# Attention phase: deeper ring of exponentiated score tiles, value matmuls issued in pairs of key tiles, and waits on the previous phase's stores

A Trainium2 kernel in raw Bass, reviewed for correctness before it was run.

## The reference

~~~python
import numpy as np
import jax
import jax.numpy as jnp
def _softmax(x, axis=-1):
    return jax.nn.softmax(x, axis=axis)
def _gelu(x):
    return jax.nn.gelu(x, approximate=True)
def _silu(x):
    return jax.nn.silu(x)
def _sigmoid(x):
    return jax.nn.sigmoid(x)
def _layernorm(x, axis=-1, eps=1e-05):
    m = jnp.mean(x, axis=axis, keepdims=True)
    v = jnp.var(x, axis=axis, keepdims=True)
    return (x - m) / jnp.sqrt(v + eps)
def _scatter_add(tgt, idx, src, axis=0):
    return tgt.at[idx].add(src)
def _segment_sum(src, seg, n):
    return jax.ops.segment_sum(src, seg, n)
kernel_name = 'mk_seq_postln_d1_jaxref_r4_e3fa3f'
def setup_inputs(seed: int=0):
    np.random.seed(seed)
    _w = jnp.asarray
    def _L0_attn_setup():
        import jax, jax.numpy as jnp
        import numpy as np
        B, L, C = (2, 512, 256)
        H, POS = (8, 16)
        D = C // H
        MAXS = 32
        S = MAXS + 1
        MAX_FREQ, MIN_FREQ = (16.0, 1.0)
        SCALE = POS ** (-0.5)
        key = jax.random.key(seed)
        ks = jax.random.split(key, 12)
        def w(k, shape, s=0.02):
            return jax.random.normal(k, shape, dtype=jnp.float32) * s
        return {'x': jax.random.normal(ks[0], (B, L, C), dtype=jnp.float32), 'w_wave': w(ks[1], (C, 3 * H)), 'b_wave': w(ks[2], (3 * H,)), 'w_query': w(ks[3], (C, H * POS)), 'b_query': w(ks[4], (H * POS,)), 'key_weight': w(ks[5], (POS,)), 'w_se1': w(ks[6], (C, C // 4)), 'b_se1': w(ks[7], (C // 4,)), 'w_se2': w(ks[8], (C // 4, C)), 'b_se2': w(ks[9], (C,)), 'w_out': w(ks[10], (C, C))}
    _L0_attn_in = _L0_attn_setup()
    def _L0_ffn_setup():
        import jax, jax.numpy as jnp
        import numpy as np
        B, N, D, H, E = (4, 256, 256, 16, 8)
        DK = D // H
        HID = 4 * D
        EPS = 1e-05
        def _layernorm(x, w, b):
            m = jnp.mean(x, axis=-1, keepdims=True)
            v = jnp.mean(jnp.square(x - m), axis=-1, keepdims=True)
            return (x - m) * jax.lax.rsqrt(v + EPS) * w + b
        def _msa(x, w_qkv, w_proj):
            b, n, d = x.shape
            qkv = (x @ w_qkv).reshape(b, n, 3, H, DK)
            q = qkv[:, :, 0].transpose(0, 2, 1, 3)
            k = qkv[:, :, 1].transpose(0, 2, 1, 3)
            v = qkv[:, :, 2].transpose(0, 2, 1, 3)
            attn = jnp.einsum('bhnd,bhmd->bhnm', q, k) * (1.0 / np.sqrt(DK))
            attn = jax.nn.softmax(attn, axis=-1)
            y = jnp.einsum('bhnm,bhmd->bhnd', attn, v)
            y = y.transpose(0, 2, 1, 3).reshape(b, n, d)
            return y @ w_proj
        def _moe_mlp(x, gate_w, gate_b, w1, w2):
            b, n, d = x.shape
            xf = x.reshape(b * n, d)
            logits = xf @ gate_w + gate_b
            one_hot = jax.nn.one_hot(jnp.argmax(logits, axis=-1), E, dtype=xf.dtype)
            h = jax.nn.gelu(jnp.einsum('td,edh->teh', xf, w1), approximate=True)
            y = jnp.einsum('teh,ehd->ted', h, w2)
            out = jnp.einsum('te,ted->td', one_hot, y)
            return out.reshape(b, n, d)
        key = jax.random.key(seed)
        ks = jax.random.split(key, 8)
        s = 0.02
        return {'x': jax.random.normal(ks[0], (B, N, D), jnp.float32), 'ln1_w': jnp.ones((D,), jnp.float32), 'ln1_b': jnp.zeros((D,), jnp.float32), 'w_qkv': jax.random.normal(ks[1], (D, 3 * D), jnp.float32) * s, 'w_proj': jax.random.normal(ks[2], (D, D), jnp.float32) * s, 'ln2_w': jnp.ones((D,), jnp.float32), 'ln2_b': jnp.zeros((D,), jnp.float32), 'gate_w': jax.random.normal(ks[3], (D, E), jnp.float32) * s, 'gate_b': jnp.zeros((E,), jnp.float32), 'w1': jax.random.normal(ks[4], (E, D, HID), jnp.float32) * s, 'w2': jax.random.normal(ks[5], (E, HID, D), jnp.float32) * s}
    _L0_ffn_in = _L0_ffn_setup()
    _d = {'L0_attn_x': _L0_attn_in['x'], 'L0_attn_w_wave': _L0_attn_in['w_wave'], 'L0_attn_b_wave': _L0_attn_in['b_wave'], 'L0_attn_w_query': _L0_attn_in['w_query'], 'L0_attn_b_query': _L0_attn_in['b_query'], 'L0_attn_key_weight': _L0_attn_in['key_weight'], 'L0_attn_w_se1': _L0_attn_in['w_se1'], 'L0_attn_b_se1': _L0_attn_in['b_se1'], 'L0_attn_w_se2': _L0_attn_in['w_se2'], 'L0_attn_b_se2': _L0_attn_in['b_se2'], 'L0_attn_w_out': _L0_attn_in['w_out'], 'L0_ffn_ln1_w': _L0_ffn_in['ln1_w'], 'L0_ffn_ln1_b': _L0_ffn_in['ln1_b'], 'L0_ffn_w_qkv': _L0_ffn_in['w_qkv'], 'L0_ffn_w_proj': _L0_ffn_in['w_proj'], 'L0_ffn_ln2_w': _L0_ffn_in['ln2_w'], 'L0_ffn_ln2_b': _L0_ffn_in['ln2_b'], 'L0_ffn_gate_w': _L0_ffn_in['gate_w'], 'L0_ffn_gate_b': _L0_ffn_in['gate_b'], 'L0_ffn_w1': _L0_ffn_in['w1'], 'L0_ffn_w2': _L0_ffn_in['w2']}
    _x0 = _d['L0_attn_x']
    _d['L0_attn_x'] = jax.random.normal(jax.random.fold_in(jax.random.key(seed), 1), (4, 1024, 256), dtype=_x0.dtype)
    del _x0
    return _d
def reference(L0_attn_x, L0_attn_w_wave, L0_attn_b_wave, L0_attn_w_query, L0_attn_b_query, L0_attn_key_weight, L0_attn_w_se1, L0_attn_b_se1, L0_attn_w_se2, L0_attn_b_se2, L0_attn_w_out, L0_ffn_ln1_w, L0_ffn_ln1_b, L0_ffn_w_qkv, L0_ffn_w_proj, L0_ffn_ln2_w, L0_ffn_ln2_b, L0_ffn_gate_w, L0_ffn_gate_b, L0_ffn_w1, L0_ffn_w2):
    def _L0_attn_ref(x, w_wave, b_wave, w_query, b_query, key_weight, w_se1, b_se1, w_se2, b_se2, w_out):
        import jax, jax.numpy as jnp
        import numpy as np
        B, L, C = (2, 512, 256)
        H, POS = (8, 16)
        D = C // H
        MAXS = 32
        S = MAXS + 1
        MAX_FREQ, MIN_FREQ = (16.0, 1.0)
        SCALE = POS ** (-0.5)
        b, l, c = x.shape
        stride_grid = jnp.arange(-MAXS // 2, MAXS // 2 + 1, dtype=x.dtype)
        wp = jax.nn.silu(x @ w_wave + b_wave).reshape(b, l, 3, H)
        freq = jax.nn.sigmoid(wp[:, :, 0, :]) * (MAX_FREQ - MIN_FREQ) + MIN_FREQ
        phase = jnp.tanh(wp[:, :, 1, :]) * MAX_FREQ
        decay = jax.nn.sigmoid(wp[:, :, 2, :]) * 9.5 + 0.5
        freq_avg = freq.mean(-1)
        phase_avg = phase.mean(-1)
        decay_avg = decay.mean(-1)
        q = jax.nn.silu(x @ w_query + b_query).reshape(b, l, H, POS)
        centers = jnp.arange(l, dtype=x.dtype)
        sample_pos = centers[None, :, None] + stride_grid[None, None, :] * freq_avg[..., None] + phase_avg[..., None]
        valid = (sample_pos >= 0) & (sample_pos < l)
        idx = jnp.clip(sample_pos.astype(jnp.int32), 0, l - 1)
        values = jnp.take_along_axis(x[:, :, None, :], idx[:, :, :, None], axis=1)
        values = values.reshape(b, l, S, H, D).transpose(0, 1, 3, 2, 4)
        rel = jnp.abs(stride_grid)[None, None, None, :] * freq_avg[:, :, None, None]
        qk = jnp.einsum('blhd,d->blh', q, key_weight)
        scores = qk[..., None] * rel * SCALE
        env = jnp.exp(-rel / jnp.clip(decay_avg, 0.1, None)[:, :, None, None])
        mask = valid[:, :, None, :]
        scores = jnp.where(mask, scores, -jnp.inf)
        attn = jax.nn.softmax(scores, axis=-1) * env * mask.astype(x.dtype)
        attn = attn / (attn.sum(-1, keepdims=True) + 1e-08)
        out = jnp.einsum('blhsd,blhs->blhd', values, attn).reshape(b, l, c)
        se = jax.nn.sigmoid(jax.nn.silu(out @ w_se1 + b_se1) @ w_se2 + b_se2)
        out = out * se
        out = jax.nn.silu(out @ w_out)
        return out
    def _L0_ffn_ref(x, ln1_w, ln1_b, w_qkv, w_proj, ln2_w, ln2_b, gate_w, gate_b, w1, w2):
        import jax, jax.numpy as jnp
        import numpy as np
        B, N, D, H, E = (4, 256, 256, 16, 8)
        DK = D // H
        HID = 4 * D
        EPS = 1e-05
        def _layernorm(x, w, b):
            m = jnp.mean(x, axis=-1, keepdims=True)
            v = jnp.mean(jnp.square(x - m), axis=-1, keepdims=True)
            return (x - m) * jax.lax.rsqrt(v + EPS) * w + b
        def _msa(x, w_qkv, w_proj):
            b, n, d = x.shape
            qkv = (x @ w_qkv).reshape(b, n, 3, H, DK)
            q = qkv[:, :, 0].transpose(0, 2, 1, 3)
            k = qkv[:, :, 1].transpose(0, 2, 1, 3)
            v = qkv[:, :, 2].transpose(0, 2, 1, 3)
            attn = jnp.einsum('bhnd,bhmd->bhnm', q, k) * (1.0 / np.sqrt(DK))
            attn = jax.nn.softmax(attn, axis=-1)
            y = jnp.einsum('bhnm,bhmd->bhnd', attn, v)
            y = y.transpose(0, 2, 1, 3).reshape(b, n, d)
            return y @ w_proj
        def _moe_mlp(x, gate_w, gate_b, w1, w2):
            b, n, d = x.shape
            xf = x.reshape(b * n, d)
            logits = xf @ gate_w + gate_b
            one_hot = jax.nn.one_hot(jnp.argmax(logits, axis=-1), E, dtype=xf.dtype)
            h = jax.nn.gelu(jnp.einsum('td,edh->teh', xf, w1), approximate=True)
            y = jnp.einsum('teh,ehd->ted', h, w2)
            out = jnp.einsum('te,ted->td', one_hot, y)
            return out.reshape(b, n, d)
        x = x + _msa(_layernorm(x, ln1_w, ln1_b), w_qkv, w_proj)
        x = x + _moe_mlp(_layernorm(x, ln2_w, ln2_b), gate_w, gate_b, w1, w2)
        return x
    x = L0_attn_x
    x = _layernorm(x + _L0_attn_ref(x, L0_attn_w_wave, L0_attn_b_wave, L0_attn_w_query, L0_attn_b_query, L0_attn_key_weight, L0_attn_w_se1, L0_attn_b_se1, L0_attn_w_se2, L0_attn_b_se2, L0_attn_w_out), axis=-1)
    x = _layernorm(x + _L0_ffn_ref(x, L0_ffn_ln1_w, L0_ffn_ln1_b, L0_ffn_w_qkv, L0_ffn_w_proj, L0_ffn_ln2_w, L0_ffn_ln2_b, L0_ffn_gate_w, L0_ffn_gate_b, L0_ffn_w1, L0_ffn_w2), axis=-1)
    return x
_drawn_inputs = setup_inputs
def setup_inputs(seed=0):
    import zlib
    import numpy as np
    out = dict(_drawn_inputs(seed))
    spreads = {'L0_ffn_ln1_w': (1.0, 0.6),
     'L0_ffn_ln1_b': (0.0, 0.8),
     'L0_ffn_ln2_w': (1.0, 0.6),
     'L0_ffn_ln2_b': (0.0, 2.0),
     'L0_ffn_gate_b': (0.0, 0.75)}
    factors = {'L0_attn_b_wave': 4.817,
     'L0_attn_w_query': 8.0,
     'L0_attn_b_query': 21.73,
     'L0_attn_key_weight': 8.0,
     'L0_attn_w_se1': 8.0,
     'L0_attn_b_se1': 53.975,
     'L0_attn_w_se2': 8.0,
     'L0_attn_b_se2': 42.81,
     'L0_ffn_w_qkv': 6.678,
     'L0_ffn_w_proj': 7.295,
     'L0_ffn_gate_w': 3.828,
     'L0_ffn_w1': 3.577,
     'L0_ffn_w2': 3.571}
    for name, (base, spread) in spreads.items():
        noise = np.random.default_rng([zlib.crc32(name.encode()), seed]).standard_normal(out[name].shape)
        drawn = base * np.exp(spread * noise) if base else spread * noise
        out[name] = jnp.asarray(drawn.astype(out[name].dtype))
    for name, factor in factors.items():
        out[name] = (out[name] * factor).astype(out[name].dtype)
    return out
~~~

## The kernel before

This version passed the check below.

Parts that the change does not touch are left out, as marked.

~~~python
import concourse.bass as bass
from concourse import mybir
from contextlib import ExitStack
F32 = mybir.dt.float32
BF16 = mybir.dt.bfloat16
I32 = mybir.dt.int32
U16 = mybir.dt.uint16
ALU = mybir.AluOpType
ACT = mybir.ActivationFunctionType
AX = mybir.AxisListType
P = 128
B, L, C = 4, 1024, 256
TOKENS = B * L
TILES = TOKENS // P
BT = L // P
KC = C // P
WH, POS, REACH = 8, 16, 16
WINDOWS = 17 * P + 4 * 2 * 16
WD = C // WH
STEPS = 2 * REACH + 1
NW = 3 * WH + WH * POS
SE = C // 4
H, DK = 16, 16
E, HID = 8, 1024
MT = TILES + E - 1
REGION = TOKENS + P
ROW = 2 * C + 4
EPS = 1e-5
# ... lines 29 to 40 left out
def build(nc, io, dr):
    with ExitStack() as top:
        sems = {}
        def sem(name):
            assert name not in sems
            sems[name] = top.enter_context(nc.semaphore(name))
            return sems[name]
        def sb(ctx, name, shape, dt=F32):
            return ctx.enter_context(nc.sbuf_tensor(name, shape, dt))
        def ps(ctx, name, shape, dt=F32):
            return ctx.enter_context(nc.psum_tensor(name, shape, dt))
# ... lines 52 to 91 left out
class Grid:
    NK = REACH + 1
    FAR = 100
    EDGE = 16
    OUTSIDE = -1.0e6
    LANES = WH * TILES
    PORTIONS = [range(0, 1), range(1, 2), range(2, B)]
    LOCATED, RANGED, SPACED = 1, 2, 3
    EVENTS = 3
    SPOTS = 3
# ... lines 102 to 188 left out
def project_waves(nc, sem, sb, ps, io, ident, identb, grid):
# ... lines 190 to 205 left out
    MADE = 9
    WARMING, WAITING = 9, 7
# ... lines 208 to 384 left out
def wave_sampling(nc, sem, sb, ps, io, dr, ident, identb, par, A, grid, gates, later, later_in, opening):
    MAGIC = 1.5 * 2.0 ** 23
    NEAR, EDGE = 2, Grid.EDGE
    G = 4
    QUAD = WH // 2
# ... lines 390 to 395 left out
    WTOT = sum(width[0])
    assert WTOT == sum(width[1]) == WINDOWS
    slots = [[(j, r) for j in range(BT) for r in range(G) if j in near(g, r)] for g in range(2)]
    NS = len(slots[0])
    assert NS == len(slots[1])
    HEADS = QUAD * NS + G
    CH = 7
    NCH = 3
    UCH = NCH * (1 + WH)
    WMAX = max(map(max, width))
    RING = 3
    KSTEPS, KSTEP0 = 3, 6
    FULL0, FREE0, READY0, MM0, OUT0, ROUNDED0 = 2 * UCH, RING, WH * G, 2, 2, 2
    XLOADS = 16 * (1 + 2 * WH)
# ... lines 410 to 415 left out
    with ExitStack() as ctx:
        AT = [sb(ctx, f"ws_AT{q}", [P, HEADS, P]) for q in range(2)]
        KB = [opening.steps, sb(ctx, "ws_steps", [P, WTOT], BF16)]
        HB = sb(ctx, "ws_hit", [P, WTOT], BF16)
        HT = [opening.hits, sb(ctx, "ws_hitT", [P, NS + G, P], BF16)]
        AE = [sb(ctx, f"ws_AE{q}", [P, G, QUAD, 2, EDGE]) for q in range(2)]
        HE = sb(ctx, "ws_hitE", [P, G, QUAD, 2, EDGE], BF16)
# ... lines 423 to 439 left out
        NK, LANES = Grid.NK, Grid.LANES
        hold = AT[0][:].rearrange("p s l -> p (s l)")
        P_, X = (hold[:, i * LANES * NK:(i + 1) * LANES * NK].rearrange("p (u k b n) -> p u k b n", u=2, k=NK, b=B // 2) for i in range(2))
# ... lines 443 to 445 left out
        POWERS, SUMS = 5, 3
        COPIED, NEAREST, DECAYED, LOGGED = 1, 2, 3, 2 * POWERS + 1
        TURNED, SUMMED = 1, 2 * SUMS + 2
        PORTIONS = len(Grid.PORTIONS)
        NORMAL = PORTIONS * Grid.EVENTS + 3
        def weighed(u):
            return PORTIONS * Grid.EVENTS + 1 + u
        def power(u, e):
            return u * POWERS + e
        def exped(b):
            return power(b // 2, DECAYED + 1 + b % 2)
        def argued(b):
# ... lines 458 to 464 left out
        with nc.Block() as block, nc.allow_non_contiguous_dma(reason="per-channel vectors"):
# ... lines 466 to 525 left out
            def _(a):
# ... lines 527 to 552 left out
                def unit(n, g, first, last):
                    for h in range(WH):
                        exps(n, g, h)
                        if h == 1 and not first:
                            drain(n - 1, 0)
                        if h == 5 and not first:
                            drain(n - 1, 1)
                        if not last:
# ... lines 561 to 565 left out
                def nearest(u):
# ... lines 567 to 569 left out
                    a.wait_ge(ranges, grid.event(u + 1, grid.SPACED))
                    nc.scalar.activation(P_[:, u, 0, :, :], am[:, b, 1, :], ACT.Exp, scale=-1.0).then_inc(powers, 1)
                    nc.scalar.activation(env[:, t, :], grid.reach[:, t, :], ACT.Exp, scale=-1.0).then_inc(powers, 1)
                def normal_exps(b):
                    a.wait_ge(sums, argued(b))
                    nc.scalar.activation(P_[:, b // 2, 1:NK, b % 2, :],
                                         pA[b % RING][:].rearrange("p (k n) -> p k n", k=REACH), ACT.Exp).then_inc(powers, 1)
                PLACE, LOCATE = (1, 3, 4, 6), (0, 0, 2, 3)
                nearest(0)
# ... lines 579 to 610 left out
            def _(dve):
# ... lines 612 to 615 left out
                def steps(n, g, r, link):
                    w, k = width[g][r], n * G + r
                    t, u = slice(n * G + r, n * G + r + 1), r % 2
                    if link == 0:
                        dve.wait_ge(raw_ready, k + 1)
                        v.tensor_scalar(step[u][:, 0:w], raw[u][:, 0:w], MAGIC, MAGIC, ALU.add, ALU.subtract).then_inc(whole, 1)
                    elif link == 1:
                        dve.wait_ge(whole, k + 1)
                        v.tensor_scalar(step[u][:, 0:w], step[u][:, 0:w], float(REACH), float(-REACH), ALU.min, ALU.max).then_inc(rounded, 1)
                    elif link == 2:
                        dve.wait_ge(rounded, ROUNDED0 + k + 1)
                        v.tensor_scalar(size[u][:, 0:w].bitcast(U16), step[u][:, 0:w].bitcast(U16), 0x7FFF, None,
                                        ALU.bitwise_and).then_inc(sized, 1)
                    elif link == LATER:
                        dve.wait_ge(placed, k + 1)
                        v.scalar_tensor_tensor(out=pos[u][:, 0:w], in0=pos[u][:, 0:w], scalar=par["phase"][:, t],
                                               in1=mrows(g, r), op0=ALU.add, op1=ALU.subtract).then_inc(kstep, 1)
                    elif link == LATER + 1:
                        dve.wait_ge(kstep, KSTEP0 + k * KSTEPS + 1)
                        dve.wait_ge(full, FULL0 + (n - 1) * UCH + NCH)
                        dve.wait_ge(hit_edge, n * G)
                        v.tensor_scalar(HB[:, cols(g, r)],
                                        pos[u][:, 0:w].bitcast(U16).rearrange("p (n two) -> p n two", two=2)[:, :, 1],
                                        float(0x3F80), None, ALU.is_lt).then_inc(kstep, 1)
                    elif link == LATER + 2:
                        dve.wait_ge(sized, k + 1)
                        dve.wait_ge(ready, READY0 + (n - 1) * (WH * G))
# ... lines 643 to 668 left out
                APART, LATER = 4, 5
# ... lines 670 to 673 left out
                def weigh(u):
                    t = grid.half(u)
                    dve.wait_ge(powers, power(u, DECAYED))
                    c.link(v.scalar_tensor_tensor(out=share[:, u, :, :], in0=env[:, t, :].rearrange("p t k -> p k t"), scalar=1e-8,
                                                  in1=grid.cnt[:, t, :].rearrange("p t k -> p k t"), op0=ALU.add, op1=ALU.mult))
                    dve.wait_ge(powers, exped(2 * u + 1))
                    def by_tile(a):
                        return a[:, u, :, :, :].rearrange("p k b (t h) -> p (k b t) h", h=WH)
# ... lines 682 to 711 left out
            def _(pe):
                pe.sem_inc(full, FULL0)
                pe.sem_inc(mm, MM0)
                def turn(n, g, h, c):
                    if c == 0 and h is None:
                        pe.wait_ge(kstep, KSTEP0 + (n + 1) * G * KSTEPS)
                    elif c == 0:
                        pe.wait_ge(ready, READY0 + (n * WH + h + 1) * G)
                    q = (c if h is None else NCH * (1 + h) + c)
# ... lines 721 to 764 left out
                NJ = 1 + G + NEAR
                AT0, AT1 = (18, 19, 21, 22, 24, 25, 26), (5, 7, 8, 10, 11, 13, 14)
                assert NCH * 5 + RING <= AT0[0] and RING <= AT1[0] and len(AT0) == len(AT1) == NJ
                def unit(n, g, first, last):
                    for q in range(UCH):
                        turn(n, g, q // NCH - 1 if q >= NCH else None, q % NCH)
                        if q in AT1 and not first:
                            products(n - 1, 1 - g, 1, AT1.index(q))
                        if q in AT0:
                            if q == AT0[0] and g == 0:
                                pe.wait_ge(x_in[n // 2 % 2], XLOADS * (n // 4 + 1))
                            products(n, g, 0, AT0.index(q))
# ... lines 777 to 782 left out
                def arguments(b):
                    if b >= RING:
                        pe.wait_ge(powers, exped(b - RING))
                    for n in range(2):
                        last = nc.tensor.matmul(pA[b % RING][:, n * 512:(n + 1) * 512], amT[:, b * P:(b + 1) * P],
# ... lines 788 to 800 left out
                add_up(1)
                pe.wait_ge(powers, exped(B - 1))
                unit(0, 0, True, False)
                for i in range(B - 1):
# ... lines 805 to 810 left out
                for k in range(KC):
                    for h in range(2):
                        last = nc.tensor.matmul(squeezed[h * SE:(h + 1) * SE, :], gates[0][:, k, :],
                                                opening.oT[:, 0, k, h * opening.HALF:(h + 1) * opening.HALF], start=(k == 0), stop=(k == KC - 1))
                last.then_inc(opening.se1, 1)
                for i in range(2):
# ... lines 817 to 825 left out
class Opening:
    T = 4
    N = T * P
    HALF = N // 2
    EXCITES = 2 * KC
    def __init__(self, sem, sb):
# ... lines 832 to 835 left out
        self.th, self.gated = (xe[:, i * KC * self.N:(i + 1) * KC * self.N].rearrange("p (k n) -> p k n", k=KC) for i in range(2))
        self.xc, self.s1 = steps[:, 0:self.T * C].rearrange("p (t c) -> p t c", c=C), hits[:, 0:self.HALF]
        self.residuals = [x[:, i * self.T * C:(i + 1) * self.T * C].rearrange("p (t c) -> p t c", c=C) for i in range(2)]
        self.hb2 = sb("gp_hb2", [P, KC])
# ... lines 840 to 848 left out
class Scores:
    STACK = [(0, 0), (0, 1), (1, 0), (1, 1), (0, 2), (2, 0)]
    ROWS = DK * len(STACK)
    FULL = ROWS + 3
    RING = 4
    PIECES = 2 * BT
    MAXIMA = 2 * PIECES
    TOPS = 4
    TURN = 5
    PER = MAXIMA // BT
    EARLY = (BT - TURN) * PER
    LOADS = 2 * len(STACK) * 16
def attention_buffers(sem, sb):
# ... lines 862 to 869 left out
    a.v_in = [sem(f"at_v_in{i}") for i in range(a.RING)]
    a.y0_out, a.v_out, a.split_out = sem("gp_y_out"), sem("gp_v_out"), [sem(f"gp_split_out{i}") for i in range(4)]
    a.one_rows, a.red, a.mxmm, a.topped, a.topT, a.split, a.rows_in = (sem("at_" + n) for n in (
        "ones", "reduced", "maxima", "top", "topT", "top_split", "top_rows"))
# ... lines 874 to 889 left out
def gate_and_project(nc, sem, sb, ps, io, dr, ident, weights, w_in, opening, att):
    T, N, HALF, EXCITES = opening.T, opening.N, opening.HALF, opening.EXCITES
    CHUNKS = TOKENS // N
    PARTS = 6
# ... lines 894 to 904 left out
    pA, pO, pM = ps("gp_pA", [P, KC, N]), ps("gp_pO", [P, T, C]), ps("gp_pM", [P, N])
    p1, pE = pA[:, 0, 0:HALF], pO[:].rearrange("p (h k) c -> p h k c", k=KC)
    negT = pM[0:att.PIECES, 0:P]
    LATE = [pM[:], pO[:, 0:2, :].rearrange("p t c -> p (t c)"), pO[:, 2:4, :].rearrange("p t c -> p (t c)")]
    AHEAD = 2
    FIRST = CHUNKS - att.MAXIMA // 8
# ... lines 911 to 916 left out
    waited = sem("gp_waited")
    y_out, v_out, s_out = att.y0_out, att.v_out, att.split_out
    INV = 6
    oT_d = dr["outT"].rearrange("(k p) n -> p k n", p=P)
    x_d = io["L0_attn_x"].rearrange("b l c -> (b l) c")
    WAITS = 16 * (len(weights) + 2)
# ... lines 923 to 930 left out
    with nc.Block() as block, nc.allow_non_contiguous_dma(reason="per-channel vectors"):
        @block.sync
        def _(sp):
# ... lines 934 to 946 left out
            def store_v(c):
                sp.wait_ge(vd, c * 2 + 2)
                sp.dma_start(tokens(dr["v"], c), vb[:].rearrange("p t h d -> p t (h d)")).then_inc(v_out, 16)
            def load_scores(u):
                done = L // N * 16
                for q in range(4):
                    sp.wait_ge(s_out[q], done)
                sp.wait_ge(v_out, done)
                def part(d, n):
                    return d[n, u * (2 * DK):(u + 1) * (2 * DK), 0:L].rearrange("(h d) n -> d h n", d=DK)
# ... lines 957 to 989 left out
        def _(a):
# ... lines 991 to 1010 left out
            def top(c, q):
# ... lines 1012 to 1015 left out
                a.activation(split[q][:, 1, :], rest[q][:], ACT.Copy).then_inc(midd, 1)
            def values(c, q):
                a.wait_ge(part, c * PARTS + q + 1)
                a.wait_ge(v_out, c * 16)
                if c == 0:
                    a.wait_ge(ones, 3)
                a.copy(vb[:, 2 * (q - 4):2 * (q - 4) + 2, :, 0:DK],
                       pQ[q % 3][:].rearrange("p (t h d) -> p t h d", t=2, h=H)).then_inc(vd, 1)
            def chunk(i, prev, more):
# ... lines 1025 to 1034 left out
                if prev is not None:
                    top(prev, 3)
                    values(prev, 4)
                    values(prev, 5)
                z(i)
            ahead(a, chunk)
            for q in range(4):
                top(CHUNKS - 1, q)
            for q in range(4, 6):
                values(CHUNKS - 1, q)
            nc.scalar.activation(warm[:], hb2[:, 0:1], ACT.Exp)
        @block.vector
        def _(dve):
# ... lines 1048 to 1170 left out
        def _(pe):
# ... lines 1172 to 1190 left out
            def squeeze(i):
# ... lines 1192 to 1196 left out
                for k in range(KC):
                    for h in range(2):
                        last = nc.tensor.matmul(pA[h * SE:(h + 1) * SE, 0, 0:HALF], wse1[:, k, :],
                                                oT[:, bass.ds(i % 2, 1), k, h * HALF:(h + 1) * HALF], start=(k == 0), stop=(k == KC - 1))
                last.then_inc(se1, 1)
            def excite(i):
# ... lines 1203 to 1209 left out
            def peak(n):
# ... lines 1211 to 1214 left out
                if w:
# ... lines 1216 to 1218 left out
                    if m >= 3:
                        pe.wait_ge(att.red, n - 2)
                elif n:
                    pe.wait_ge(att.red, n)
                nc.tensor.matmul(LATE[n % 3] if w else pM[:], att.qst[w][0:att.ROWS, h, nt * P:(nt + 1) * P],
# ... lines 1224 to 1252 left out
                    for q in range(3, PARTS):
                        parts(prev, q)
                        peaks(i, q + 2)
                pe.wait_ge(silu1, i + 2 if more else i + 1)
                for t in range(T):
                    pe.wait_ge(n1d, i * T + t + 1)
                    for k in range(KC):
                        last = nc.tensor.transpose(pA[:, k, t * P:(t + 1) * P], n1[:, t, k * P:(k + 1) * P], ident[:])
                last.then_inc(turned, 1)
            ahead(pe, chunk)
            pe.wait_ge(att.topped, 1)
            pe.wait_ge(att.red, att.MAXIMA)
            nc.tensor.transpose(negT, att.top_[:], ident[:]).then_inc(att.topT, 1)
            peak(att.MAXIMA)
            peak(att.MAXIMA + 1)
            n = att.MAXIMA + 2
            for q in range(PARTS):
                parts(CHUNKS - 1, q)
                for _ in range(1 if q < 4 else 3):
                    peak(n)
                    n += 1
def attention(nc, sem, sb, ps, io, dr, ident, w2, w_in, later, later_in, first, yn, y_out, att, pads_sent):
    UNITS = B * H // 2
    STACK, ROWS, FULL, RING, LOADS = att.STACK, att.ROWS, att.FULL, att.RING, att.LOADS
    PIECES, MAXIMA, TOPS, TURN, PER = att.PIECES, att.MAXIMA, att.TOPS, att.TURN, att.PER
    HALF = L // 2
    CHUNKS = TOKENS // HALF
    PV0 = 2
    BANKS = 3
    ORDER = "SSMSMVMSM"
    qst, kst, vst, mx, top_, tail, top3 = att.qst, att.kst, att.vst, att.mx, att.top_, att.tail, att.top3
    ld, v_in, one_rows, red, mxmm = att.ld, att.v_in, att.one_rows, att.red, att.mxmm
    topped, topT, split, rows_in = att.topped, att.topT, att.split, att.rows_in
    pt = [sb(f"at_p{i}", [P, 2, HALF]) for i in range(4)]
    oe = sb("at_oe", [P, HALF])
    rden = sb("at_rden", [P, 8, 2])
    pst = [ps(f"at_pst{i}", [P, HALF]) for i in range(BANKS)]
    pmx = [ps(f"at_pmx{i}", [P, HALF]) for i in range(BANKS)]
    yT = sb("at_first_yT", [P, KC, HALF])
    padrow, padded = sb("at_padrow", [P, ROW]), sem("at_padded")
    pacc, pm = ps("at_pacc", [P, HALF]), ps("at_pm", [P, 8, 2, 2 * DK])
    scored, exped, pv = (sem("at_" + n) for n in ("scored", "exp", "pv"))
    oed, oT, yd, rd = (sem("at_" + n) for n in ("acc_out", "outT", "y", "rden"))
    negT = pm[0:PIECES, 0:2, :, :].rearrange("p t h d -> p (t h d)")
    pY, pO = pmx[0:KC], [pmx[(KC + n) % BANKS][:].rearrange("p (t c) -> p t c", c=C) for n in range(2)]
    with nc.Block() as block, nc.allow_non_contiguous_dma(reason="per-channel vectors"):
        def bank(w, k):
            return (w * (4 * BT) + k) % BANKS
        def since(w, k):
            return max(0, w * (4 * BT) + k - BANKS + 1)
        def beside(w, u, s):
            ahead, m = (1, (BT - TURN + s) * PER) if s < TURN else (2, (s - TURN) * PER)
            if w + ahead >= UNITS:
                return []
            return [(w + ahead, (u + ahead) % RING, m + n) for n in range(PER)]
        def turns(w):
            return w + 1 < UNITS
        def units(unit):
            for w in range(UNITS):
                unit(w, w // RING, w % RING)
        @block.sync
        def _(sp):
# ... lines 1315 to 1342 left out
            def unit(w, i, u):
                first, left = w == 0, w + 3 < UNITS
                if left and not first:
                    sp.wait_ge(pv, PV0 + w * BT)
                    load(i if u == 0 else i + 1, (u + 3) % RING)
                if u % 2:
                    q, hc = u // 2, HID // P // 2
                    sp.dma_start(w2[:, q * hc:(q + 1) * hc, bass.ds(i, 1), :],
                                 io["L0_ffn_w2"][bass.ds(i, 1), q * hc * P:(q + 1) * hc * P, :].rearrange("e (t p) n -> p t e n", p=P)).then_inc(w_in, 16)
                elif not first:
                    store_y(w - 1, i if u else i - 1, (u - 1) % RING)
                if turns(w):
                    store_top(w + 1, (u + 1) % RING)
                if w % 2 == 0 and 0 < w <= 2 * E:
                    pad(w // 2 - 1)
            load(0, 2)
            load(0, 3)
            for dst, src in later:
                sp.dma_start(dst, src).then_inc(later_in, 16)
            for done in [att.y0_out, att.v_out] + att.split_out:
                sp.wait_ge(done, 16 * CHUNKS)
            units(unit)
            per_batch = H // 2 // RING
            for n in range(2):
                sp.wait_ge(y_out[n], 32 * per_batch)
            def tokens(d, i):
                return d[i * first.T * P:(i + 1) * first.T * P, :].rearrange("(t p) c -> p t c", p=P)
            sp.dma_start(first.yc[:], tokens(dr["Y"], 0)).then_inc(first.y_in, 16)
            sp.dma_start(first.y0[:], tokens(dr["y0"], 0)).then_inc(first.y0_in[0], 16)
            sp.wait_ge(first.turned, 1)
            sp.dma_start(first.yc[:], tokens(dr["Y"], 1)).then_inc(first.y_in, 16)
            store_y(UNITS - 1, UNITS // RING - 1, RING - 1)
            for n in range(2):
                sp.wait_ge(y_out[n], 32 * per_batch * (B - 1))
            sp.wait_ge(w_in, 16 * 2 * E)
            sp.wait_ge(pads_sent, 16 * E)
            sp.wait_ge(later_in, 16 * len(later))
        @block.gpsimd
        def _(pool):
            nc.gpsimd.memset(padrow[:], 0.0).then_inc(padded, 1)
            pool.wait_ge(padded, 1)
            nc.gpsimd.iota(padrow[:, 2 * C:2 * C + 1].bitcast(I32), pattern=[[1, 1]], base=TOKENS, channel_multiplier=1,
                           allow_small_or_imprecise_dtypes=True).then_inc(padded, 1)
        @block.scalar
        def _(a):
            def out(w):
                a.wait_ge(pv, PV0 + (w + 1) * BT)
                a.wait_ge(oT, w)
                a.copy(oe[:], pacc[:]).then_inc(oed, 1)
            def unit(w, i, u):
                for s in range(BT):
                    for k in range(4 * s, 4 * s + 4):
                        a.wait_ge(scored, w * (4 * BT) + k + 1)
                        a.wait_ge(pv, w * BT + s + 1)
                        a.activation(pt[k // 2 % 4][:, k % 2, :], pst[bank(w, k)][:], ACT.Exp).then_inc(exped, 1)
                    if s == 0 and w:
                        out(w - 1)
            units(unit)
            out(UNITS - 1)
        @block.vector
        def _(dve):
            v = nc.vector
            def maximum(w, u, m):
                dve.wait_ge(mxmm, w * MAXIMA + m + 1)
                v.reduce_max(mx[u % 2][:, m // 2, m % 2:m % 2 + 1], pmx[bank(w, m)][:], AX.X).then_inc(red, 1)
            def tops(w, u):
                dve.wait_ge(red, (w + 1) * MAXIMA)
                v.tensor_tensor(top_[:], mx[u % 2][:, :, 0], mx[u % 2][:, :, 1], ALU.max).then_inc(topped, 1)
            def split_tops(w, u, link):
                t = top3[u % 2]
                if link == 0:
                    dve.wait_ge(topT, w + 1)
                    ins = (v.tensor_scalar(t[:, 0, :], negT, -1.0, None, ALU.mult))
                elif link == 1:
                    dve.wait_ge(split, w * TOPS + link)
                    ins = (v.scalar_tensor_tensor(out=tail[:], in0=negT, scalar=-1.0, in1=t[:, 0, :], op0=ALU.mult, op1=ALU.subtract))
                elif link == 2:
                    dve.wait_ge(split, w * TOPS + link)
                    ins = (v.tensor_copy(t[:, 1, :], tail[:]))
                else:
                    dve.wait_ge(split, w * TOPS + link)
                    ins = (v.tensor_tensor(t[:, 2, :], tail[:], t[:, 1, :], ALU.subtract))
# ... lines 1425 to 1434 left out
            def unit(w, i, u):
                first = w == 0
                for s in range(BT):
                    ms = beside(w, u, s)
                    for n in range(PER):
                        if ms:
                            maximum(*ms[n])
                        if s == 2 and not first:
                            if n == 1:
                                invert(w - 1)
                            if n == 2:
                                normalise(w - 1, i if u else i - 1, (u - 1) % RING)
                        if turns(w):
                            if s == TURN - 1 and n == PER - 1:
                                tops(w + 1, u + 1)
                            link = (s - TURN) * PER + n - 1
# ... lines 1451 to 1457 left out
            ins.then_inc(first.yTd, 1)
            invert(UNITS - 1)
            normalise(UNITS - 1, UNITS // RING - 1, RING - 1)
            dve.wait_ge(first.outed, 1)
            dve.wait_ge(first.y0_in[0], 16)
# ... lines 1463 to 1466 left out
        def _(pe):
            def maximum(w, u, m):
# ... lines 1469 to 1471 left out
                if since(w, m):
                    pe.wait_ge(red, since(w, m))
                nc.tensor.matmul(pmx[bank(w, m)][:], qst[u][0:ROWS, h, nt * P:(nt + 1) * P],
                                 kst[u][0:ROWS, h, kh * HALF:(kh + 1) * HALF], start=True, stop=True).then_inc(mxmm, 1)
            def turn_tops(w):
                pe.wait_ge(topped, w + 1)
                nc.tensor.transpose(negT, top_[:], ident[:]).then_inc(topT, 1)
            def turn_out(w):
                pe.wait_ge(oed, w + 1)
                pmf = pm[:].rearrange("p (t x) h d -> p t (x h d)", x=2)
                for t in range(4):
                    last = nc.tensor.transpose(pmf[:, t, :], oe[:, t * P:(t + 1) * P], ident[:])
                last.then_inc(oT, 1)
            def scores(w, u, k):
                t, p, h = k // 4, k // 2 % 2, k % 2
                if since(w, k):
                    pe.wait_ge(exped, since(w, k))
                nc.tensor.matmul(pst[bank(w, k)][:], kst[u][:, h, t * P:(t + 1) * P],
                                 qst[u][:, h, p * HALF:(p + 1) * HALF], start=True, stop=True).then_inc(scored, 1)
            def values(w, u, s):
                pe.wait_ge(exped, w * (4 * BT) + 4 * s + 4)
                if s == 0:
                    pe.wait_ge(oed, w)
                for p in range(2):
                    for h in range(2):
                        at = (2 * p + h) * 2 * DK
                        last = nc.tensor.matmul(pacc[at:at + 2 * DK, :], vst[u][:, s, h, :],
                                                pt[(2 * s + p) % 4][:, h, :], start=(s == 0), stop=(s == BT - 1))
                last.then_inc(pv, 1)
            def turn_first(t):
                if t == 0:
                    pe.wait_ge(first.y_in, 16)
                    pe.wait_ge(red, UNITS * MAXIMA)
                for k in range(KC):
                    last = nc.tensor.transpose(pY[k][:, t * P:(t + 1) * P], first.yc[:, t, k * P:(k + 1) * P], ident[:])
                if t == first.T - 1:
                    last.then_inc(first.turned, 1)
            def project_first(t):
                if t == 0:
                    pe.wait_ge(later_in, 16 * len(later))
                    pe.wait_ge(first.yTd, 1)
                for k in range(KC):
                    last = nc.tensor.matmul(pO[t // 2][:, t % 2, :], yT[:, k, t * P:(t + 1) * P], first.wp[:, k, :],
                                            start=(k == 0), stop=(k == KC - 1))
                if t == first.T - 1:
                    last.then_inc(first.outed, 1)
            def unit(w, i, u):
                final = w == UNITS - 1
                begun = w == 0
                pe.wait_ge(rows_in, (w + 1) * 48)
                pe.wait_ge(v_in[u], (i + 1) * 16)
                for s in range(BT):
                    ms = beside(w, u, s)
                    k, n = 4 * s, 0
                    for what in ORDER:
                        if what == "S":
                            scores(w, u, k)
                            k += 1
                        elif what == "M":
                            if ms:
                                maximum(*ms[n])
                            n += 1
                        elif what == "V":
                            if s == TURN and turns(w):
                                if not begun:
                                    pe.wait_ge(yd, w)
                                turn_tops(w + 1)
                            if s:
                                values(w, u, s - 1)
                            elif not begun:
                                values(w - 1, (u - 1) % RING, BT - 1)
                            if s == 2 and not begun:
                                if turns(w - 1):
                                    pe.wait_ge(split, (w + 1) * TOPS)
                                turn_out(w - 1)
                    if final and TURNED <= s < TURNED + first.T:
                        turn_first(s - TURNED)
                    if final and s >= PROJECTED:
                        project_first(s - PROJECTED)
            TURNED, PROJECTED = 1, 6
            pe.sem_inc(pv, PV0)
            pe.wait_ge(one_rows, RING)
            units(unit)
            project_first(BT - PROJECTED)
            values(UNITS - 1, RING - 1, BT - 1)
            project_first(BT - PROJECTED + 1)
            pe.wait_ge(yd, UNITS - 1)
            turn_out(UNITS - 1)
def projection_weights(sb, io):
    Q = 32
    wp, gw, gb = sb("pg_wproj", [P, KC, C]), sb("pg_gw", [P, KC, Q]), sb("pg_gb", [P, E])
    ln_w, ln_b = sb("pg_lnw", [P, KC]), sb("pg_lnb", [P, KC])
    loads = [(wp[:], io["L0_ffn_w_proj"].rearrange("(k p) n -> p k n", p=P)),
             *((gw[:, :, q:q + E], io["L0_ffn_gate_w"].rearrange("(k p) n -> p k n", p=P)) for q in range(0, Q, E)),
             (gb[:], io["L0_ffn_gate_b"].rearrange("(o n) -> o n", o=1).to_broadcast([P, E])),
             (ln_w[:], io["L0_ffn_ln2_w"].rearrange("(k p) -> p k", p=P)),
             (ln_b[:], io["L0_ffn_ln2_b"].rearrange("(k p) -> p k", p=P))]
    return (wp, gw, gb, ln_w, ln_b), loads
def project_and_route(nc, sem, sb, ps, io, dr, ident, weights, w_in, expert, at, first, y_out, first_rows, rows_in, w1, w1_in, x2, pads_sent):
    SIZES = [4] * (TILES // 4 - 1) + [2, 2]
    FIRST = [sum(SIZES[:i]) for i in range(len(SIZES) + 1)]
    CHUNKS = len(SIZES)
    T = max(SIZES)
    N = T * P
    INV = 2
    wp, gw, gb, ln_w, ln_b = weights
    yc = first.yc
    y0 = [first.y0, sb("pg_y0", [P, T, C])]
    yT, zT = sb("pg_yT", [P, KC, N]), sb("pg_zT", [P, KC, N])
    RING = 4
    rows = [sb(f"pg_rows{i}", [P, T, ROW]) for i in range(RING)]
    Q = 32
    back_turned, logits = sb("pg_gated", [P, T * Q]), sb("pg_logits", [P, T, E])
    top1, eq, m8, lead = sb("pg_max", [P, T]), sb("pg_eq", [P, T, E]), sb("pg_m8", [P, T, E]), sb("pg_first", [P, T])
    hot, lower, ones = sb("pg_hot", [P, T, E], BF16), sb("pg_lower", [P, P], BF16), sb("pg_ones", [P, P], BF16)
    back, next_, region = sb("pg_back", [P, E]), sb("pg_next", [P, E]), sb("pg_region", [P, E])
    place, mine, slotf = sb("pg_place", [P, T, E]), sb("pg_mine", [P, T, E]), sb("pg_slotf", [P, T])
    slot = sb("pg_slot", [P, TILES], I32)
    tiles, start, hop, ends = (sb("pg_" + n, [MT, E]) for n in ("tiles", "start", "hop", "ends"))
    below, earlier = sb("pg_below", [MT, E, E]), sb("pg_earlier", [MT, E, E])
    begun, hops, gaps = (sb("pg_" + n, [MT, E]) for n in ("begun", "hops", "gaps"))
    js, js128, exf, atf, lastf = (sb("pg_" + n, [MT, 1]) for n in ("js", "js128", "exf", "atf", "lastf"))
    st, mv, seen = sb("pg_st", [P, T, 6]), sb("pg_mv", [P, T, 2]), sb("pg_seen", [P, 1])
# ... lines 1595 to 1600 left out
    MAGIC = 1.5 * 2.0 ** 23
# ... lines 1602 to 1607 left out
    ROUTE, PLACES, CONSTS, TABLE = 6, 4, 11, 18
    WAITS = 16 * (len(weights) + Q // E - 1)
# ... lines 1610 to 1616 left out
    with nc.Block() as block, nc.allow_non_contiguous_dma(reason="per-channel vectors"):
# ... lines 1618 to 1639 left out
        def _(pool):
# ... lines 1641 to 1651 left out
            g.affine_select(out=lower[:], in_=ones[:], compare_op=ALU.is_gt, fill=0.0, base=0,
                            pattern=[[1, P]], channel_multiplier=-1).then_inc(consts, 1)
            count(back[:], [[-1, E]], base=E)
            count(next_[:], [[REGION, E]], base=P)
            count(region[:], [[REGION, E]], base=P)
# ... lines 1657 to 1678 left out
            for i in range(CHUNKS):
                send(i)
                if i and i - 1 + RING < CHUNKS:
                    number(i - 1 + RING)
        @block.scalar
        def _(a):
# ... lines 1685 to 1712 left out
            for i, prev, pp in rounds():
                if i is not None and i + 1 < CHUNKS:
                    turn_out(i + 1)
                if prev is not None:
# ... lines 1717 to 1721 left out
        def _(dve):
# ... lines 1723 to 1728 left out
            def route_chunk(i):
# ... lines 1730 to 1736 left out
                c.link(v.tensor_tensor(eq[:, 0:n, :], logits[:, 0:n, :], each_token(top1, n), ALU.is_equal))
                c.link(v.tensor_tensor(m8[:, 0:n, :], eq[:, 0:n, :], each_expert(back, n), ALU.mult))
                c.link(v.tensor_reduce(lead[:, 0:n], m8[:, 0:n, :], AX.X, ALU.max))
                v.tensor_tensor(hot[:, 0:n, :], each_token(lead, n), each_expert(back, n), ALU.is_equal).then_inc(hotd, 1)
                assert c.n == ROUTE
            def place_chunk(i, before):
# ... lines 1743 to 1808 left out
            c.did(v.tensor_scalar(hop[:, 1:E], hop[:, 1:E], float(REGION), None, ALU.add))
            c.link(v.tensor_scalar(begun[:], start[:], js[:], None, ALU.is_le))
            c.did(v.tensor_tensor(hops[:], begun[:], hop[:], ALU.mult))
            c.link(v.tensor_tensor(gaps[:], begun[:], ends[:], ALU.mult))
            c.did(v.reduce_sum(exf[:], begun[:], AX.X))
            c.did(v.reduce_sum(atf[:], hops[:], AX.X))
            c.link(v.reduce_sum(lastf[:], gaps[:], AX.X))
# ... lines 1816 to 1819 left out
        def _(pe):
# ... lines 1821 to 1870 left out
            for i, prev, pp in rounds():
                if i:
                    project(i)
                if pp is not None:
                    gate(pp)
                if i is not None and i + 1 < CHUNKS:
                    turn(i + 1)
                if prev is not None:
# ... lines 1879 to 1884 left out
def experts(nc, sem, sb, ps, io, dr, ident, w2, weights, expert, at, row, row_in, w1, w1_in):
    HC = HID // P
    ln_w, ln_b = weights[3:5]
    ROWS, WBUFS, OUTS = len(row), len(w1), 4
# ... lines 1889 to 1892 left out
    Q = 32
# ... lines 1894 to 1900 left out
    with nc.Block() as block:
# ... lines 1902 to 1964 left out
        def _(dve):
# ... lines 1966 to 1975 left out
            TURNS = 4
# ... lines 1977 to 2026 left out
SCRATCH = {
# ... lines 2028 to 2035 left out
_INS = ["L0_attn_x", "L0_attn_w_wave", "L0_attn_b_wave", "L0_attn_w_query", "L0_attn_b_query", "L0_attn_key_weight",
# ... lines 2037 to 2039 left out
def kernel(**inputs):
# ... lines 2041 to 2045 left out
    for name in _INS:
        a = _np.ascontiguousarray(inputs[name])
        arrays[f"in_{name}"] = a
        io[name] = nc.dram_tensor(f"in_{name}", list(a.shape), mybir.dt.from_np(a.dtype), kind="ExternalInput").ap()
    io["out"] = nc.dram_tensor("out_0", [B, L, C], F32, kind="ExternalOutput").ap()
    dr = {n: nc.dram_tensor(f"scratch_{n}", shape, dt, kind="Internal").ap() for n, (shape, dt) in SCRATCH.items()}
# ... lines 2052 to 2055 left out
~~~

## The change

The attention phase lets ScalarE run further ahead of the value matmuls. The ring of exponentiated score tiles `pt` grows from four to eight, and the initial credit `PV0` on `pv` grows from two to four. TensorE then issues the value products of two key tiles back to back on every second step instead of one on each step. Because the phase now covers more SBUF, ScalarE and GpSimd wait for the preceding phase's stores before they write into the newly covered bytes.

~~~diff
--- before.py
+++ after.py
@@ -1276,15 +1276,17 @@
     STACK, ROWS, FULL, RING, LOADS = att.STACK, att.ROWS, att.FULL, att.RING, att.LOADS
     PIECES, MAXIMA, TOPS, TURN, PER = att.PIECES, att.MAXIMA, att.TOPS, att.TURN, att.PER
     HALF = L // 2
     CHUNKS = TOKENS // HALF
-    PV0 = 2
+    PV0 = 4
     BANKS = 3
     ORDER = "SSMSMVMSM"
+    TOGETHER = 2
+    PT = 2 * PV0
     qst, kst, vst, mx, top_, tail, top3 = att.qst, att.kst, att.vst, att.mx, att.top_, att.tail, att.top3
     ld, v_in, one_rows, red, mxmm = att.ld, att.v_in, att.one_rows, att.red, att.mxmm
     topped, topT, split, rows_in = att.topped, att.topT, att.split, att.rows_in
-    pt = [sb(f"at_p{i}", [P, 2, HALF]) for i in range(4)]
+    pt = [sb(f"at_p{i}", [P, 2, HALF]) for i in range(PT)]
     oe = sb("at_oe", [P, HALF])
     rden = sb("at_rden", [P, 8, 2])
     pst = [ps(f"at_pst{i}", [P, HALF]) for i in range(BANKS)]
     pmx = [ps(f"at_pmx{i}", [P, HALF]) for i in range(BANKS)]
@@ -1378,8 +1380,10 @@
             sp.wait_ge(pads_sent, 16 * E)
             sp.wait_ge(later_in, 16 * len(later))
         @block.gpsimd
         def _(pool):
+            for done in [att.y0_out, att.v_out] + att.split_out:
+                pool.wait_ge(done, 16 * CHUNKS)
             nc.gpsimd.memset(padrow[:], 0.0).then_inc(padded, 1)
             pool.wait_ge(padded, 1)
             nc.gpsimd.iota(padrow[:, 2 * C:2 * C + 1].bitcast(I32), pattern=[[1, 1]], base=TOKENS, channel_multiplier=1,
                            allow_small_or_imprecise_dtypes=True).then_inc(padded, 1)
@@ -1390,12 +1394,15 @@
                 a.wait_ge(oT, w)
                 a.copy(oe[:], pacc[:]).then_inc(oed, 1)
             def unit(w, i, u):
                 for s in range(BT):
+                    if w == 0 and s == 2:
+                        for done in [att.y0_out, att.v_out] + att.split_out:
+                            a.wait_ge(done, 16 * CHUNKS)
                     for k in range(4 * s, 4 * s + 4):
                         a.wait_ge(scored, w * (4 * BT) + k + 1)
                         a.wait_ge(pv, w * BT + s + 1)
-                        a.activation(pt[k // 2 % 4][:, k % 2, :], pst[bank(w, k)][:], ACT.Exp).then_inc(exped, 1)
+                        a.activation(pt[k // 2 % PT][:, k % 2, :], pst[bank(w, k)][:], ACT.Exp).then_inc(exped, 1)
                     if s == 0 and w:
                         out(w - 1)
             units(unit)
             out(UNITS - 1)
@@ -1495,9 +1502,9 @@
                 for p in range(2):
                     for h in range(2):
                         at = (2 * p + h) * 2 * DK
                         last = nc.tensor.matmul(pacc[at:at + 2 * DK, :], vst[u][:, s, h, :],
-                                                pt[(2 * s + p) % 4][:, h, :], start=(s == 0), stop=(s == BT - 1))
+                                                pt[(2 * s + p) % PT][:, h, :], start=(s == 0), stop=(s == BT - 1))
                 last.then_inc(pv, 1)
             def turn_first(t):
                 if t == 0:
                     pe.wait_ge(first.y_in, 16)
@@ -1535,12 +1542,13 @@
                             if s == TURN and turns(w):
                                 if not begun:
                                     pe.wait_ge(yd, w)
                                 turn_tops(w + 1)
-                            if s:
-                                values(w, u, s - 1)
-                            elif not begun:
-                                values(w - 1, (u - 1) % RING, BT - 1)
+                            for back in range(TOGETHER, 0, -1):
+                                if s % TOGETHER == 0 and s:
+                                    values(w, u, s - back)
+                                elif s == 0 and not begun:
+                                    values(w - 1, (u - 1) % RING, BT - back)
                             if s == 2 and not begun:
                                 if turns(w - 1):
                                     pe.wait_ge(split, (w + 1) * TOPS)
                                 turn_out(w - 1)
@@ -1552,9 +1560,10 @@
             pe.sem_inc(pv, PV0)
             pe.wait_ge(one_rows, RING)
             units(unit)
             project_first(BT - PROJECTED)
-            values(UNITS - 1, RING - 1, BT - 1)
+            for back in range(TOGETHER, 0, -1):
+                values(UNITS - 1, RING - 1, BT - back)
             project_first(BT - PROJECTED + 1)
             pe.wait_ge(yd, UNITS - 1)
             turn_out(UNITS - 1)
 def projection_weights(sb, io):
~~~

## The check

The check is the build for the chip, then a run in the instruction-level simulator with its race detector on. The run must end, and the outputs must be finite and agree with the reference within bounds. The ways it can end:

A. it passes
B. a data race: two accesses to the same memory (SBUF, PSUM or DRAM) that nothing orders, a PSUM bank conflict among them
C. a semaphore race: a wait that different increments can meet, or an increment or clear that is not ordered with a wait and can change what the wait sees
D. deadlock or hang: instructions wait on each other for ever, whether the build finds the cycle, the simulator stops, or the run times out
E. NaN or inf turns up in an output or on the way
F. wrong values: finite, but they differ from the reference by more than the check allows
G. a read of memory that was never written or still holds another tile's data, or an access out of bounds
H. the build refuses the kernel: no space, an operand or instruction that the hardware rules do not allow, or a check of the builder such as low-precision accumulation
I. the chip stops the program with an error

## The review, before the run

**Ring `pt`, ScalarE writes, TensorE reads.** Number the steps g = 8w + s.
- ScalarE writes slots `k // 2 % PT`, which are (2s + p) % 8. TensorE reads `pt[(2 * s + p) % PT]`, the same slots. A unit uses 16 slots, a multiple of 8, so the numbering carries across units.
- Slot reuse is four steps apart. `a.wait_ge(pv, w * BT + s + 1)` with 4 credits means at least g − 3 value steps are done, so step g − 4 has finished reading. This is exact.
- TensorE reads after `pe.wait_ge(exped, w * (4 * BT) + 4 * s + 4)`. This is safe.

**Coverage of the pairs.** V at s = 2, 4, 6 does steps (0,1), (2,3), (4,5). V at s = 0 of the next unit does (6,7). The tail after `units(unit)` does (6,7) of unit 31. Each step runs once and in order, so `pv` ends at 4 + 256. `out(31)` waits for `PV0 + 32 * 8` = 260, which matches.

**Deadlock.**
- At even g, the three scores before V need `exped` up to 4g, so exps through step g − 1, so values through g − 5. Values through g − 3 are already done.
- The fourth score, after V, needs the first exp of step g, so values through g − 4. This is met.
- At odd g, the last score needs the first exp of step g, so values through g − 4. Values through g − 2 are done.
- `out(w - 1)` on ScalarE follows the s = 0 exps and needs all of unit w − 1. TensorE issues its last pair in V of s = 0, needing only `exped` ≥ 32w.
- It also needs `oT` ≥ w − 1, given by `turn_out(w - 2)` at s = 2 of unit w − 1.
- `values(w, u, 0)` now sits at s = 2 and waits `oed` ≥ w, which that `out` supplies. `turn_out(w - 1)` follows it and waits for the same count.
- VectorE's `invert` at s = 2, n = 1 comes after two maxima. TensorE issues both before V, so no cycle forms.
- In unit 31, step 7 needs the values of step 3, done at s = 4. The first-chunk projection does not wait on `pv`.

**PSUM.** The bank count stays at 3 + 3 + 1 + 1. `pacc` restarts only after `oed` ≥ w and is read only after the full `pv` count. `pm` keeps its `yd` and `split` waits.

**Input ring.** SyncE overwrites slot (u + 3) % 4 after `PV0 + w * BT`, which still means all values of unit w − 1 are done. It uses the symbol, so the larger credit follows.

**SBUF taken over from the previous phase.** This place deserves the least trust. `pt` grows by 4 × 4 KiB, so `pt[4..7]` take new bytes and `oe`, `rden`, `yT` and `padrow` move up by 16 KiB. The previous phase's stores may still be reading there.
- `pt[0..3]` come first in allocation and keep their addresses. Steps 0 and 1 use only those.
- Step 2 of unit 0 is the first to write `pt[4]`, and the waits stand exactly there, at `w == 0 and s == 2`.
- `oe` is first written in unit 1 by the same engine, after the waits.
- `rden` is written after `oT`, and `yT` at the end of VectorE's work. Both follow ScalarE's waits through `oed` and `oT`.
- `padrow` is written by GpSimd, which now waits on the same six semaphores before its memset.
- The target `16 * CHUNKS` is 128, the full total SyncE already waits for, so a partial set of increments cannot meet it.
- Those stores belong to the earlier phase and depend on nothing here.
- At the end, `pads_sent` is still awaited before the block closes.

**Space.** The phase adds 16 KiB per partition. Much of the persistent allocation is not shown. The visible buffers, with `w2` at 64 KiB and the score rings at about 40 KiB, leave room in roughly 208 KiB.

**Numerics.** The order of accumulation is unchanged: step 0 has `start`, step 7 has `stop`. Dtypes are unchanged.

The remaining doubt is an in-flight access of the earlier phase outside the six semaphores, or a tight hidden allocation.

Chances: A 86, B 5, C 1, D 3, E 0.5, F 1, G 0.5, H 2.5, I 0.5.
Forecast: A

## The result

The version passed the check. It also gave the right result on a Trainium2 chip.

## An earlier try

An earlier version of this change failed with a data race:

~~~text
RaceCondition: Single-core race (core 0)
WRITE(at_padrow) without proper synchronization with prior op READ(gp_split3) that updates gp_split_out3 to 128, but this WRITE only waited on gp_split_out3 >= 112. The prior op is SDMA packets on HWDGE queue of SP (qSPDynamicHW) engines 0,1,2,3,4,5,6,7,8,9,10,11,12,13,14,15 (#190 on engine 0).
Prior Instruction I-4939 :  SP DMACopy wait:S[gp_lo]>=32 out=[dt.bfloat16@scratch_ks_set+527872:[[4096, 128], [1048576, 3], [1, 512]]] in=[dt.bfloat16@gp_split3_set:[[1536, 128], [512, 3], [1, 512]]] queue=qSPDynamicHW mode=Copy oob_is_err=True cce_op=AluOpType.bypass single_packet=False ant_dge_precooked=True  update:S[gp_split_out3]+=16
Current Instruction I-7192 :  PL Memset out=[dt.float32@at_padrow_set:[[516, 128], [1, 516]]] mode=Const constant=0  update:S[at_padded]++1
~~~

From that version to this one:

~~~diff
--- before.py
+++ after.py
@@ -1375,30 +1375,35 @@
             sp.dma_start(first.yc[:], tokens(dr["Y"], 1)).then_inc(first.y_in, 16)
             store_y(UNITS - 1, UNITS // RING - 1, RING - 1)
             for n in range(2):
                 sp.wait_ge(y_out[n], 32 * per_batch * (B - 1))
             sp.wait_ge(w_in, 16 * 2 * E)
             sp.wait_ge(pads_sent, 16 * E)
             sp.wait_ge(later_in, 16 * len(later))
         @block.gpsimd
         def _(pool):
+            for done in [att.y0_out, att.v_out] + att.split_out:
+                pool.wait_ge(done, 16 * CHUNKS)
             nc.gpsimd.memset(padrow[:], 0.0).then_inc(padded, 1)
             pool.wait_ge(padded, 1)
             nc.gpsimd.iota(padrow[:, 2 * C:2 * C + 1].bitcast(I32), pattern=[[1, 1]], base=TOKENS, channel_multiplier=1,
                            allow_small_or_imprecise_dtypes=True).then_inc(padded, 1)
         @block.scalar
         def _(a):
             def out(w):
                 a.wait_ge(pv, PV0 + (w + 1) * BT)
                 a.wait_ge(oT, w)
                 a.copy(oe[:], pacc[:]).then_inc(oed, 1)
             def unit(w, i, u):
                 for s in range(BT):
+                    if w == 0 and s == 2:
+                        for done in [att.y0_out, att.v_out] + att.split_out:
+                            a.wait_ge(done, 16 * CHUNKS)
                     for k in range(4 * s, 4 * s + 4):
                         a.wait_ge(scored, w * (4 * BT) + k + 1)
                         a.wait_ge(pv, w * BT + s + 1)
                         a.activation(pt[k // 2 % PT][:, k % 2, :], pst[bank(w, k)][:], ACT.Exp).then_inc(exped, 1)
                     if s == 0 and w:
                         out(w - 1)
             units(unit)
             out(UNITS - 1)
         @block.vector
~~~

## Which parts matter

Each of these was run through the same check:

- the change without its part at lines 1382 to 1394 (from `nc.gpsimd.memset(padrow[:], 0.0).then_inc(padded, 1)`) of the kernel before: failed with a data race ("RaceCondition: Single-core race (core 0) / WRITE(at_padrow) without proper synchronization with prior op READ(gp_split3) that updates gp_split_out3 to 128, but this WRITE only waited on gp_split_out3 >= 112. The prior op is SDMA packets on HWDGE queue of SP (qSPDynamicHW) engines 0,1,2,3,4,5,6,7,8,9,10,11,12,13,14,15 (#190 on engine 0). / Prior Instruction I-4939 :  SP DMACopy wait:S[gp_lo]>=32 out=[dt.bfloat16@scratch_ks_set+527872:[[4096, 128], [1048576, 3], [1, 512]]] in=[dt.bfloat16@gp_split3_set:[[1536, 128], [512, 3], [1, 512]]] queue=qSPDynamicHW ")
- the change without its part at lines 1397 to 1397 (from `a.activation(pt[k // 2 % 4][:, k % 2, :], pst[bank(w, k)][:], ACT.Exp)`) of the kernel before: failed with a data race ("RaceCondition: Single-core race (core 0) / READ(at_p0) without proper synchronization with prior op WRITE(at_p0) which is Activation instruction #510, but this READ is only synchronized with Activation instructions through #509. / Prior Instruction I-7235 : ACT Activation wait:S[at_pv]>=3 out=[dt.float32@at_p0_set:[[1024, 128], [1, 512]]] in=[dt.float32@at_pst2_set:[[512, 128], [1, 512]], 0, 1, 0] func=ActivationFunctionType.Exp  update:S[at_exp]++1")
- the change without its part at lines 1499 to 1499 (from `pt[(2 * s + p) % 4][:, h, :], start=(s == 0), stop=(s == BT - 1))`) of the kernel before: failed with a data race ("RaceCondition: Single-core race (core 0) / READ(at_p0) without proper synchronization with prior op WRITE(at_p0) which is Activation instruction #518, but this READ is only synchronized with Activation instructions through #517. / Prior Instruction I-7259 : ACT Activation wait:S[at_pv]>=5 out=[dt.float32@at_p0_set:[[1024, 128], [1, 512]]] in=[dt.float32@at_pst1_set:[[512, 128], [1, 512]], 0, 1, 0] func=ActivationFunctionType.Exp  update:S[at_exp]++1")

## Why

The deeper ring, the paired value products and the new waits agree with each other. Left-out runs test the waits and both ring indices.

**Ring reuse, ScalarE after TensorE.** Number the steps g = 8w + s. ScalarE writes `pt[k // 2 % PT]`, and one step fills two slots, so with `PT = 2 * PV0` = 8 a slot returns after four steps. `a.wait_ge(pv, w * BT + s + 1)` starts from 4 credits, so at least g − 3 value steps are done and step g − 4 has been read. Tying `PT` to `PV0` keeps this exact. Five credits with eight slots would leave the `pv` wait alone one step too loose (not run).

**Both indices must use the same modulus.**
- With ScalarE left at `% 4`, the run failed on `at_p0`. The write waits `at_pv` ≥ 3 and reads `at_pst2`, which fits w = 0, s = 2, k = 8 (8 % 3 = 2). With `% 4` that write lands in slot 0. The pair issued at s = 2 is only then reading step 0 there. The three scores ahead of that pair wait for 8 exps, that is through k = 7, which agrees with "#509" against "#510".
- With TensorE left at `% 4`, the write is k = 16: `at_pv` ≥ 5, and 16 % 3 = 1 gives `at_pst1`. The pair at s = 4 starts with step 2, whose slot becomes 4 % 4 = 0. TensorE has waited only through k = 15, which agrees with "#517" against "#518".

**Bytes taken over from the phase before.** Four more 4 KiB tiles move everything allocated after `pt` upward. The earlier try shows `at_padrow` landing on `gp_split3` while the last store from it could still be reading: the count goes to 128, but the memset "only waited on gp_split_out3 >= 112". Each chunk adds 16, and before it refills `vb` the earlier phase waits only for the chunks before, in `a.wait_ge(v_out, c * 16)`. The message's 112 = 7 × 16 fits the same pattern for `gp_split3`, so the eighth store stays open when the phase ends. The new `pool.wait_ge(done, 16 * CHUNKS)` asks for 16 × 8 = 128. Leaving out the added waits brought back the same message.

**ScalarE's own wait.** `pt[4]` is first written at k = 8, which is s = 2 of unit 0, exactly where the `w == 0 and s == 2` waits stand. Steps 0 and 1 use `pt[0..3]`, which keep their places. `oe` is first written in unit 1.

**Pairs and progress.** V at s = 2, 4 and 6 issues steps (0,1), (2,3) and (4,5). Steps (6,7) come at s = 0 of the next unit, or after `units(unit)` for the last. Every step runs once and in order, so `pv` ends at 260 and `out(31)` waits for 4 + 256.

At even g, the scores before V need only exps through step g − 1, hence values through g − 5. Values through g − 3 are already done. At odd g, the last score needs values through g − 4, and g − 2 is done. Keeping the old single tail call in place of the two-step loop would leave `pv` at 259 and `out(31)` waiting for ever (by arithmetic; not run).

**What stays open.** The run without the waits removed ScalarE's and GpSimd's together and stopped at GpSimd's memset, so it does not show that ScalarE's wait is needed. No run isolates `PV0`, the pairing or the tail. The build accepted the SBUF size, but the margin is not shown.

## On a chip

The result states that this version also gave the right result on a Trainium2 chip. That one run does not cover every timing, so the ring and the takeover of SBUF rest on the code's waits. The Trainium skill's page "DMA: Bandwidth & Descriptors" says only a DMA's full semaphore count shows that its data has landed, and the waits here ask for the full total of 128.

## The review in hindsight

The forecast was right. Two steps decided it. The first was the credit count: "step g − 4 has finished reading. This is exact." The left-out runs on the two indices confirm that both engines have to use this same spacing.

The second was following the 16 KiB shift to each tile that moved and asking which engine writes it first. The review gave least trust to "SBUF taken over from the previous phase" and named `padrow` and GpSimd's wait. That is the place where the earlier try failed, on `gp_split3` with 112 instead of 128. It also matched the wait's position to the first write of `pt[4]`.

It found no false hazard. Its space argument was an estimate, and it said so. The build settled that point.

## What to carry to other kernels

When a buffer grows in a phase that reuses an earlier phase's memory, list every tile whose address moves, not only the one that grew, and for each engine that first writes one find a wait for every store of the earlier phase that may still be reading those bytes, the last one included. A pipeline that waits only for the previous chunk leaves its last store open at the end, here 112 of 128. When a ring's depth changes, change the producer's index and the consumer's index together and recount the credits against the depth.
